# A change to a kernel

A Trainium2 kernel in Tile. Each change is traced through the code before it is run; then its result is given, and at the end why.

## The inputs

From the reference program:

~~~python
kernel_name = 'mk_gnn_preln_d1_gnn_r8_bad59f'
def setup_inputs(seed: int=0):
    np.random.seed(seed)
    _w = jnp.asarray
    def _rec_inputs():
        import jax
        import jax.numpy as jnp
        _gk = jax.random.key(seed)
        x = -0.0003713 + 1 * jax.random.normal(jax.random.fold_in(_gk, 1), (12500, 256), jnp.float32)
        src = jax.random.randint(jax.random.fold_in(_gk, 2), (200000,), 0, 12500, jnp.int32)
        dst = jnp.minimum((12500 * jax.random.uniform(jax.random.fold_in(_gk, 3), (200000,)) ** 2.0).astype(jnp.int32), 99999)
        _o = jnp.argsort(dst, stable=True)
        src = src[_o]
        dst = dst[_o]
        return (x, src, dst)
    x, src, dst = _rec_inputs()
    def _L0_gnn_setup():
        import jax, jax.numpy as jnp
        import numpy as np
        N, HID, HEADS = (6250, 256, 8)
        D = HID // HEADS
        E = 100000
        def _gnn_layer(x, edge_index, Wq, bq, Wk, bk, Wv, bv, Wskip, bskip, gamma, beta):
            n = x.shape[0]
            src, dst = (edge_index[0], edge_index[1])
            q = (x @ Wq + bq).reshape(n, HEADS, D)
            k = (x @ Wk + bk).reshape(n, HEADS, D)
            v = (x @ Wv + bv).reshape(n, HEADS, D)
            logits = jnp.einsum('ehd,ehd->eh', q[dst], k[src]) / jnp.sqrt(jnp.float32(D))
            seg_max = jax.ops.segment_max(logits, dst, num_segments=n)
            expv = jnp.exp(logits - seg_max[dst])
            denom = jax.ops.segment_sum(expv, dst, num_segments=n)
            attn = expv / denom[dst]
            agg = jax.ops.segment_sum(attn[:, :, None] * v[src], dst, num_segments=n)
            out = agg.reshape(n, HID) + (x @ Wskip + bskip)
            h = jax.nn.gelu(out, approximate=False)
            y = x + h
            mu = jnp.mean(y, axis=-1, keepdims=True)
            var = jnp.var(y, axis=-1, keepdims=True)
            return (y - mu) / jnp.sqrt(var + 1e-05) * gamma + beta
        key = jax.random.key(seed)
        ks = jax.random.split(key, 12)
        s = 0.02
        x = jax.random.normal(ks[0], (N, HID), dtype=jnp.float32)
        edge_index = jax.random.randint(ks[1], (2, E), 0, N, dtype=jnp.int64)
        Wq = jax.random.normal(ks[2], (HID, HID), dtype=jnp.float32) * s
        bq = jnp.zeros((HID,), dtype=jnp.float32)
        Wk = jax.random.normal(ks[3], (HID, HID), dtype=jnp.float32) * s
        bk = jnp.zeros((HID,), dtype=jnp.float32)
        Wv = jax.random.normal(ks[4], (HID, HID), dtype=jnp.float32) * s
        bv = jnp.zeros((HID,), dtype=jnp.float32)
        Wskip = jax.random.normal(ks[5], (HID, HID), dtype=jnp.float32) * s
        bskip = jnp.zeros((HID,), dtype=jnp.float32)
        gamma = jnp.ones((HID,), dtype=jnp.float32)
        beta = jnp.zeros((HID,), dtype=jnp.float32)
        return {'x': x, 'edge_index': edge_index, 'Wq': Wq, 'bq': bq, 'Wk': Wk, 'bk': bk, 'Wv': Wv, 'bv': bv, 'Wskip': Wskip, 'bskip': bskip, 'gamma': gamma, 'beta': beta}
    _L0_gnn_all = _L0_gnn_setup()
    _L0_gnn_in = {k: v for k, v in _L0_gnn_all.items() if k in ('Wq', 'bq', 'Wk', 'bk', 'Wv', 'bv', 'Wskip', 'bskip', 'gamma', 'beta')}
    del _L0_gnn_all
    return {'x': x, 'src': src, 'dst': dst, 'L0_gnn_Wq': _L0_gnn_in['Wq'], 'L0_gnn_bq': _L0_gnn_in['bq'], 'L0_gnn_Wk': _L0_gnn_in['Wk'], 'L0_gnn_bk': _L0_gnn_in['bk'], 'L0_gnn_Wv': _L0_gnn_in['Wv'], 'L0_gnn_bv': _L0_gnn_in['bv'], 'L0_gnn_Wskip': _L0_gnn_in['Wskip'], 'L0_gnn_bskip': _L0_gnn_in['bskip'], 'L0_gnn_gamma': _L0_gnn_in['gamma'], 'L0_gnn_beta': _L0_gnn_in['beta']}
~~~

## The kernel

This version passes the check below. Parts that the changes do not touch are left out, as marked.

~~~python
import bisect
import math
from contextlib import ExitStack
import concourse.bass as bass
import concourse.tile as tile
from concourse import mybir
from concourse._compat import with_exitstack
# ... lines 8 to 13 stand in the diff
AF = mybir.ActivationFunctionType
OP = mybir.AluOpType
AX = mybir.AxisListType
SP = mybir.EngineType.SP
ACT = mybir.EngineType.Activation
PE = mybir.EngineType.PE
DVE = mybir.EngineType.DVE
# ... lines 21 to 23 left out
P = 128
HEADS = 8
BIG = 1.0e38
OFF = 1 << 20
EPS = 1e-5
S = 8
K = 3
CH = K * P
WN = 64
NARROW = {0: 0, 2: 32, 1: 64, 3: 96}
WNN = 32
USED = {WNN: 30, WN: 60}
FIN_FIRST, WALKED = 15, 47
HALF = P // 2
SURE = 51
DENSE = 16
SKIP = 6128
FIRST = 72
RUNS = (16, 7, 6, 5, 5, 4, 4, 4, 4, 3, 3, 3, 3, 3, 3, 3)
ROUNDS = ((0, 4), (4, 8), (8, 12), (12, 16))
# ... lines 44 to 49 stand in the diff
NOWHERE = 96.0
IN_RANGE = "every node's number in the tables made on the chip is clamped to the list of nodes"
@with_exitstack
def gnn_kernel(ctx: ExitStack, tc: tile.TileContext, x, src, dst, Wq, bq, Wk, bk, Wv, bv,
               Wskip, bskip, gamma, beta, out):
    nc = tc.nc
    N, HID = x.shape
    E = src.shape[0]
# ... lines 58 to 60 left out
    KV = 2 * HID
    NBLK = N // P + 1
# ... lines 63 to 66 left out
    consts = ctx.enter_context(tc.tile_pool(name="consts", bufs=1))
    h_tab = dram.tile([NP + WN, HID], F32, name="h_tab")
    kv_tab = dram.tile([NP, KV], F32, name="kv_tab")
    ident = consts.tile([P, P], F32, name="ident")
    make_identity(nc, ident)
# ... lines 72 to 86 left out
    def pieces(b3, b, scale):
        with tc.tile_pool(name="pcs", bufs=1) as pool:
# ... lines 89 to 94 left out
            nc.gpsimd.tensor_scalar(left[:, 0, :], b, scale, None, op0=OP.mult)
# ... lines 96 to 112 left out
    def transposed(pool, psum, h):
        ps = psum.tile([P, KC, P], F32, name="ps_t")
        for c in range(KC):
            nc.tensor.transpose(ps[:, c, :], h[:, c * P:(c + 1) * P], ident)
        hT = pool.tile([P, KC, P], F32, name="hT")
        return hT, nc.scalar.copy(hT, ps)
# ... lines 119 to 128 left out
    def project(plan, check):
# ... lines 130 to 135 left out
        def aside(zero, biases):
# ... lines 137 to 141 left out
            for i, (b3, scale) in enumerate(((b_q3, qscale), (b_s3, 1.0), (b_o3, 1.0))):
                yield from pieces(b3, biases[:, i, :], scale)
# ... lines 144 to 148 left out
        with tc.tile_pool(name="proj_c", bufs=1) as cpool, \
                tc.tile_pool(name="proj", bufs=2) as pool, \
                tc.tile_pool(name="proj_ps", bufs=2, space=PSUM) as psum:
# ... lines 152 to 188 left out
            def normalise(i):
# ... lines 190 to 194 left out
                nc.scalar.activation(h_of[g][:, b, :], x_in[g][:, b, :], AF.Relu,
                                     scale=nr[:, b, 1:2], bias=nr[:, b, 0:1])
# ... lines 197 to 201 left out
            def turn(i):
                ps = psum.tile([P, KC, P], F32, name="ps_t")
                h = h_of[group[i]][:, i - starts[group[i]], :]
                for c in range(KC):
                    nc.tensor.transpose(ps[:, c, :], h[:, c * P:(c + 1) * P], ident)
                hT = pool.tile([P, KC, P], F32, name="hT", bufs=4)
                nc.scalar.copy(hT, ps)
# ... lines 209 to 214 left out
            zero = cpool.tile([WN, HID], F32, name="zero")
# ... lines 216 to 223 left out
            for _ in range(WARM):
                nc.tensor.transpose(warm[:, 0, :], ident, ident)
            measured = summed = counted = scaled = normalised = ahead = 0
            rooted, waiting, full, ends = [], [], [], [a + n for a, n in zip(starts, sizes)]
            filler, rest = aside(zero, biases), 0
# ... lines 229 to 257 left out
            rest = next(plan)
            for i in range(NBLK):
# ... lines 260 to 283 left out
                hT = turned.pop(i)
# ... lines 285 to 315 left out
                if rest < 0:
                    rest += 1
                    next(check, None)
                else:
                    rest -= 1
                if rest == 0:
                    rest = next(plan, NBLK)
# ... lines 323 to 327 left out
    def queries(q_tab):
        with tc.tile_pool(name="qry", bufs=2) as pool, \
                tc.tile_pool(name="qry_ps", bufs=2, space=PSUM) as psum:
            for b in range(NBLK):
# ... lines 332 to 340 left out
                nc.scalar.copy(q, ps)
                nc.sync.dma_start(q_tab[b * P:(b + 1) * P, :], q)
    def finish(pool, psum, n, xt, sums, weights, h, b_s, bet, o):
# ... lines 344 to 362 left out
        for b in range(n):
            nc.scalar.activation(o[:, b, :], o[:, b, :], AF.Identity, scale=rstd[:, b:b + 1],
# ... lines 365 to 369 left out
    NST = next(n for n in range(K, P)
               if S * ((n - 1) * (CH - 1) + KL * P - 1) >= E - SKIP + ROOM)
    HOLDS = (NST - 1) * (CH - 1) + KL * P - 1
# ... lines 373 to 381 left out
    near = pl.tile([6 * S, S * WN], BF16, name="near")
    near_n = pl.tile([6 * S, 4 * WNN + 4 * WN], BF16, name="near_n")
    e_tab = dram.tile([NST, 6 * S, CH], BF16, name="e_tab")
    pen_tab = dram.tile([NST, 2, S, CH + 1], BF16, name="pen_tab")
    run_tab = dram.tile([P, SIDE * sum(RUNS) + P], F32, name="run_tab")
    cnt_tab = dram.tile([P, NBLK, DENSE], I16, name="cnt_tab")
    with tc.tile_pool(name="pln", bufs=1) as pool, tc.tile_pool(name="pln_e", bufs=1) as ep, \
            tc.tile_pool(name="pln_ps", bufs=1, space=PSUM) as psum:
        with tc.manual_schedule():
            project(*make_plan(tc, pool, ep, psum, src, dst, N, HOLDS, NST, NT, dram, ident,
# ... lines 392 to 394 left out
    with tc.If(fits > 0) as branch:
        table = dram.tile([S, NT, SUMS], F32, name="table")
        walk_streams(tc, N, HID, NST, KL, many, ident, idx, d0_row, slot_row, near, near_n, e_tab, pen_tab,
                     h_tab, kv_tab, table, x, out, w_q, w_s, one_row, b_q3, b_s3, b_o3,
                     gam, beta, eps, run_tab, cnt_tab, own, Wk, bk, Wv, bv)
    with branch.Else():
# ... lines 401 to 403 left out
        walk_partitions(tc, src, dst, N, NP, HID, ident, flag, q_tab, kv_tab, gtab, dram)
        with tc.tile_pool(name="gfin", bufs=2) as pool, \
                tc.tile_pool(name="gfin_c", bufs=1) as cpool, \
                tc.tile_pool(name="gfin_ps", bufs=2, space=PSUM) as psum:
# ... lines 408 to 438 left out
def fetch_edges(nc, t, a, E, C):
    full, rest = divmod(E, C)
# ... lines 441 to 443 left out
    if rest:
        nc.gpsimd.dma_start(t[full:full + 1, :rest], a[full * C:].rearrange("(p c) -> p c", p=1))
# ... lines 446 to 457 left out
def make_plan(tc, pool, ep, psum, src, dst, N, HOLDS, NST, NT, dram, ident, flag, idx, d0_row,
              slot_row, e_tab, pen_tab, run_tab, own):
    nc = tc.nc
    E = src.shape[0]
    D = P * own.shape[1] // HEADS
    STEP = CH - 1
    SPARE = S * HOLDS - (E - SKIP)
    NR = sum(RUNS)
    C = -(-max(E, SKIP + (S - 1) * HOLDS + STEP * NST + 1) // P)
# ... lines 467 to 483 left out
    ones = pool.tile([P, CH], BF16, name="row_ones")
# ... lines 485 to 499 left out
    step = pool.tile([NST, 1], F32, name="step")
    nc.gpsimd.iota(step, pattern=[[0, 1]], base=0, channel_multiplier=STEP,
                   allow_small_or_imprecise_dtypes=True)
    slot = pool.tile([NST, CH], F32, name="slot_n")
    nc.gpsimd.iota(slot, pattern=[[1, CH]], base=0, channel_multiplier=0,
# ... lines 505 to 518 left out
    sch = pool.tile([NST + 2, S, CH], I32, name="sch", tag="sch")
    nc.gpsimd.memset(sch[NST:], 0)
    d = ep.tile([P, C + 1], F32, name="chk_d")
    def check():
        nc.scalar.copy(d[:, C:], nxt_i)
        for a in range(0, C, C // 3):
            nc.scalar.copy(d[:, a:min(C, a + C // 3)], dst_i[:, a:min(C, a + C // 3)])
# ... lines 526 to 532 left out
    def plan():
# ... lines 534 to 551 left out
        less = pool.tile([P, DENSE + 1, FIRST], BF16, name="less", tag="dch")
        part = pool.tile([P, DENSE + 1], BF16, name="part")
# ... lines 554 to 582 left out
        ps = psum.tile([P, DENSE + 1], F32, name="ps_w")
# ... lines 584 to 596 left out
        at = pool.tile([NST, S], F32, name="at_f")
# ... lines 598 to 725 left out
        def tables():
# ... lines 727 to 729 left out
            pen = pool.tile([NST, S, CH + 1], BF16, name="pen", tag="sch")
            nc.vector.memset(pen[:, :, 0:1], -BIG)
            nc.vector.memset(pen[:, :, CH:], -BIG)
            for s in range(S):
                nc.vector.tensor_tensor(pen[:, s, 1:CH], u[:, s, 1:], u[:, s, :CH - 1],
# ... lines 735 to 740 left out
            yield from each(pen[:, :, 1:CH], pen[:, :, 1:CH], AF.Identity, BIG, low_pen)
# ... lines 742 to 750 left out
            one = row(1)
            for s in range(S):
                nc.vector.tensor_tensor(one[:, s], sf[:, s], nought[:, s], op=OP.subtract)
                if s % 2:
                    yield 1
            stored(1, one)
            for r in (3, 4):
                stored(r, ones[:NST, None, :].to_broadcast([NST, S, CH]))
# ... lines 759 to 763 left out
        sf_wide = pool.tile([NST + 2, S, CH], F32, name="sf", tag="dch")
        sf = sf_wide[:NST]
        for s in range(S + 4):
            if s < S:
                nc.scalar.copy(sf_wide[:, s], sch[:, s])
            if s >= 4:
                ps = psum.tile([P, K, NST + 2], F32, name="ps_i")
                for j in range(K):
                    nc.tensor.transpose(ps[:, j, :], sf_wide[:, s - 4, j * P:(j + 1) * P],
                                        ident[:NST + 2, :NST + 2])
# ... lines 774 to 778 left out
        line = pool.tile([1, 3, S], F32, name="line")
# ... lines 780 to 796 left out
        for i, w in enumerate((WNN, WN)):
# ... lines 798 to 810 left out
        F = NST * S
# ... lines 812 to 829 left out
        nc.vector.tensor_scalar(full, done, float(P), None, op0=OP.is_ge)
# ... lines 831 to 842 left out
        one = pool.tile([1, F], F32, name="one", tag="ge_t")
        nc.vector.memset(one, 1.0)
        gvu = ep.tile([1, 3, F], F32, name="gvu", tag="hd")
        yield from spend(1)
        nc.vector.tensor_tensor_scan(gvu[:, 0], one, more_b, 0.0, op0=OP.mult, op1=OP.add)
# ... lines 848 to 868 left out
        ps = psum.tile([2, P], F32, name="ps_w")
        nc.tensor.transpose(ps, worst, ident)
# ... lines 871 to 874 left out
        nc.tensor.transpose(ps1, both, ident[:2, :2])
# ... lines 876 to 907 left out
        ps = psum.tile([1, 3, P], F32, name="ps_w")
        for i in range(3):
            nc.tensor.transpose(ps[:, i, :], k[:, 5 + i:6 + i], ident)
# ... lines 911 to 926 left out
def make_near(tc, near, near_n):
    nc = tc.nc
    wide = S * WN
    with tc.tile_pool(name="near", bufs=1) as pool:
# ... lines 931 to 944 left out
        for out, cols in ((near, wide), (near_n, near_n.shape[1])):
            shape = [6 * S, cols]
            n = pool.tile(shape, F32, name="near_m")
            if cols == wide:
                iota(n, [[0, S], [1, WN]])
                for s, at in NARROW.items():
                    lo = s * WN + at % WN
                    rest = s * WN + (at + WNN) % WN
                    iota(n[:, lo:lo + WNN], [[1, WNN]])
                    nc.gpsimd.memset(n[:, rest:rest + WNN], NOWHERE)
            else:
                iota(n[:, :P], [[0, 4], [1, WNN]], -1)
                iota(n[:, P:], [[0, 4], [1, WN]], -1)
# ... lines 958 to 968 left out
            if cols == wide:
                iota(grp, [[1, S], [0, WN]])
            else:
                for s, at in NARROW.items():
                    iota(grp[:, at:at + WNN], [[0, WNN]], s)
                iota(grp[:, P:], [[1, 4], [0, WN]], 4)
# ... lines 975 to 985 left out
            if cols < wide:
                ends = pool.tile([6 * S, 1], F32, name="near_e")
                nc.gpsimd.tensor_sub(ends, pick[:, 3:4], pick[:, 5:6])
                for a, w in ((0, WNN), (P, WN)):
                    first = slice(a, a + 4 * w, w)
# ... lines 991 to 993 left out
def walk_streams(tc, N, HID, NST, KL, many, ident, idx, d0_row, slot_row, near, near_n, e_tab, pen_tab, h_tab,
# ... lines 995 to 997 left out
    KV = kv_tab.shape[1]
# ... lines 999 to 1005 left out
    NB2 = (h_tab.shape[0] - WN) // (2 * P)
    NR = sum(RUNS)
# ... lines 1008 to 1013 left out
    def keep(ins):
        before = latest.get(ins.ins.engine)
        if before is not None:
            behind(ins, before)
        latest[ins.ins.engine] = ins.ins.name
        return ins
# ... lines 1020 to 1026 left out
    class Pair:
# ... lines 1028 to 1069 left out
        def turn(self):
            ps = self.ps_h()
            for b in range(2):
                for c in range(KC):
                    self.keep(nc.tensor.transpose(ps[:, b, c, :], self.h[:, b, c * P:(c + 1) * P],
                                                  ident))
            self.hT = self.pool.tile([P, 2, KC, P], F32, name="hT", bufs=1)
            self.keep(nc.scalar.copy(self.hT, ps))
# ... lines 1078 to 1082 left out
        def skip(self, part=None):
            if not part:
                self.ps = self.ps_o()
                self.keep(nc.tensor.matmul(self.ps, one_row, twice(b_s3), start=True, stop=False,
                                           skip_group_check=True))
            for b in range(2) if part is None else (part,):
                for c in range(KC):
                    self.keep(nc.tensor.matmul(self.ps[:, b, :], self.hT[:, b, c, :], w_s[:, c, :],
                                               start=False, stop=False, skip_group_check=True))
        def add(self):
            for b in range(2):
                self.keep(nc.tensor.matmul(self.ps[:, b, :], ident, self.o[:, b, :], start=False,
                                           stop=True, skip_group_check=True))
# ... lines 1096 to 1115 left out
        def normal(self):
            for b in range(2):
                self.keep(nc.scalar.activation(self.g[:, b, :], self.g[:, b, :], AF.Identity,
                                               scale=self.rstd[:, b:b + 1],
# ... lines 1120 to 1136 left out
        def shifted(self):
            self.xb = hot_ps.tile([P, 2, HID], F32, name="ps_hot")
            self.keep(nc.tensor.matmul(self.xb, one_row, twice(b_o3), start=True, stop=False,
                                       skip_group_check=True))
            for b in range(2):
                self.keep(nc.tensor.matmul(self.xb[:, b, :], ident, self.x[:, b, :], start=False,
                                           stop=True, skip_group_check=True))
        def scale(self, first=nc.vector, then=nc.vector):
# ... lines 1145 to 1162 left out
    class Half(Pair):
# ... lines 1164 to 1197 left out
        def store(self, part, queue=nc.sync):
            self.put(self.rows_of(out, self.nodes[part]), self.parts(self.y)[part], queue)
    rest = []
    with ExitStack() as es:
        def pool_of(name, bufs, **kw):
            return es.enter_context(tc.tile_pool(name=name, bufs=bufs, **kw))
        one = pool_of("wk1", 1)
        gath = pool_of("gath", 6)
        early = pool_of("early", 3)
        hold = pool_of("hold", 2)
        hot = pool_of("hot", 2)
        work = pool_of("work", 2)
        fin = pool_of("fin", 2)
        qe_ps = pool_of("qe_ps", 2, space=PSUM)
        hot_ps = pool_of("hot_ps", 2, space=PSUM)
        xt_ps = pool_of("xt_ps", 1, space=PSUM)
        ag_ps = pool_of("ag_ps", 1, space=PSUM)
        ones = one.tile([P, 1], F32, name="ones")
# ... lines 1216 to 1221 stand in the diff
        low = one.tile([P, P], BF16, name="low")
        less_b = one.tile([P, 1], F32, name="less_b")
        nc.vector.memset(pin, BIG)
        wden = []
        for i in range(2):
            t = one.tile([P, S, HEADS], F32, name=f"wden{i}")
# ... lines 1228 to 1231 left out
        dummy = one.tile([1, 2], F32, name="dummy")
# ... lines 1233 to 1237 left out
        step = [dict() for _ in range(NST + 3)]
        def where(s):
            return (0, NARROW[s], WNN) if s in NARROW else (s // 2 - 1, s % 2 * WN, WN)
        def prefetch(c):
            g = step[c]
            g["et"] = early.tile([6 * S, CH], BF16, name="et")
            keep(nc.sync.dma_start(g["et"], e_tab[c]))
        def penalties(c):
            g = step[c]
            g["pen"] = early.tile([P, CH + 1], BF16, name="pen", bufs=2)
            keep(nc.sync.dma_start(g["pen"], bass.AP(
                tensor=pen_tab.tensor, offset=pen_tab.offset + c * 2 * S * (CH + 1),
                ap=[[CH + 1, 2 * S], [0, HEADS], [1, CH + 1]])))
        def windows(c):
            hw = step[c]["hw"] = hold.tile([P, 3, HID], F32, name="hw")
# ... lines 1253 to 1261 left out
        def turn_windows(c, part):
            g = step[c]
            tiles = (range(1), range(1, 3))[part]
            ps = hot_ps.tile([P, 2, KC, P], F32, name="ps_hot")[:, :len(tiles)]
            for r, i in enumerate(tiles):
                for k in range(KC):
                    keep(nc.tensor.transpose(ps[:, :, k, r::2] if part else ps[:, 0, k, :],
                                             g["hw"][:, i, k * P:(k + 1) * P], ident))
            turns(latest[PE], (1, 2)[part])
            g["hwT"] = hold.tile([P, 2, KC, P], F32, name="hwT", bufs=1)[:, :len(tiles)]
# ... lines 1272 to 1281 stand in the diff
            for b in range(n):
                for k in range(KC):
# ... lines 1284 to 1290 stand in the diff
                ins = nc.gpsimd.indirect_dma_start(
                    out=t[:, s, :], out_offset=None, in_=kv_tab[:, :],
                    in_offset=bass.IndirectOffsetOnAxis(ap=idx[:, s, j, c:c + 1], axis=0))
                if s == 0 and behind:
                    tc.add_manual_dep(ins.ins, behind, mybir.DependencyInfo(
                        mybir.DependencyClass.Sync, mybir.DependencyReason.DATA),
                        reason="turn of the gathers")
            step[c].setdefault("kv", []).append(t)
        waiting = []
# ... lines 1300 to 1306 left out
        def turns(behind, n=1):
            for _ in range(n):
                if waiting:
                    gather_row(*waiting.pop(0), behind)
        def gather_next(c, j):
            if c + 2 < NST and j < tiles_of(c + 2):
                t = gath.tile([P, S, KV], F32, name="kv")
                step[c + 2].setdefault("kv", []).append(t)
# ... lines 1315 to 1321 stand in the diff
            turns(latest[PE], (1, 0, 0, 2)[i])
            keep(nc.scalar.activation(step[c]["to_e"][:, i, :], ps[:, :CH], AF.Relu, scale=-1.0,
                                      bias=ones))
        def hot_n(c, j):
            n = near_n.shape[1]
            if j == 0:
                step[c]["to_n"] = (hot.tile([P, K, n], F32, name="to_n", bufs=1) if c < NST - 1
                                   else done[0].spare(n)[:, None, :])
            ps = hot_ps.tile([P, S * WN], F32, name="ps_hot")[:, :n]
            keep(nc.tensor.matmul(ps, step[c]["et"][:, j * P:(j + 1) * P], near_n, start=True,
                                  stop=True))
            turns(latest[PE], (1, 0, 1)[j])
            keep(nc.scalar.activation(step[c]["to_n"][:, j, :], ps, AF.Relu, scale=-1.0,
                                      bias=ones))
        def spread(c, j, half):
# ... lines 1337 to 1347 stand in the diff
            g = step[c]
            assert all(row[1:3] != (c, j) for row in waiting)
            k = g["kv"][j][:, 4 * half:4 * half + 4, :HID].rearrange("p (a b) d -> p a b d", a=2)
            keep(nc.vector.tensor_tensor(k, g["qe", half].rearrange("p b a d -> p a b d"), k,
                                         op=OP.mult))
        def total(c, j):
# ... lines 1354 to 1364 left out
        def turn(c, j):
# ... lines 1366 to 1370 left out
            keep(nc.tensor.transpose(g["xt"][:SH, j * P:(j + 1) * P], g["L"][:, j, :], ident))
            turns(latest[PE], (2, 2, 1)[j])
            if j == 0:
                keep(nc.scalar.copy(g["xt"][:SH, 0:1],
                                    low0 if c == 0 else step[c - 1]["M"][:, CH - 1:]))
        def maxima(c):
# ... lines 1377 to 1379 left out
            M = g["M"] = work.tile([SH, CH], F32, name="M", bufs=1)[:, :n]
            W = g["W"] = work.tile([SH, CH], F32, name="W", bufs=1)[:, :n]
# ... lines 1382 to 1386 left out
        def turn_back(c):
            g = step[c]
            for j in range(tiles_of(c)):
                keep(nc.tensor.transpose(weight(c, j), g["W"][:, j * P:(j + 1) * P],
                                         ident[:SH, :SH]))
        def products(c):
            step[c]["vw"] = [work.tile([P, S, SUMS], F32, name="vw", bufs=K) for _ in range(K)]
        def weights(c, streams=slice(0, S)):
# ... lines 1395 to 1397 left out
            keep(nc.scalar.copy(wden[c % 2][0:1, streams],
                                g["kv"][0][0:1, streams, HID - HEADS:HID]))
            for j in range(1, tiles_of(c)):
                keep(nc.scalar.copy(g["vw"][j][:, :, :HEADS],
                                    weight(c, j).rearrange("p (s h) -> p s h", s=S)))
        def weigh(c, j, streams=slice(0, S), engine=None):
# ... lines 1404 to 1418 left out
        def add_up(c, i, tiles=range(K)):
            g = step[c]
            streams = [s for s in range(S) if where(s)[0] == i]
            if tiles[0] == 0 and i == 0 and c > NST - 3:
                g["ps", i] = (bank(2)() if c == NST - 2 else logits)[:, :SUMS]
            elif tiles[0] == 0:
                g["ps", i] = (hot_ps.tile([P, 2 * HID], F32, name="ps_hot")
                              if i == 1 or i == 2 and c > NST - 3 else
                              ag_ps.tile([P, 2 * HID], F32, name="ps_a"))[:, :SUMS]
            ps = g["ps", i]
            for j in tiles:
                for s in streams:
                    _, at, w = where(s)
                    keep(nc.tensor.matmul(ps[at:at + w, :],
                                          g["to_n"][:, j, i * P + at:i * P + at + w],
                                          g["vw"][j][:, s, :], start=j == 0,
                                          stop=j == tiles_of(c) - 1, skip_group_check=True))
            if tiles[-1] < tiles_of(c) - 1:
# ... lines 1437 to 1443 left out
            def kept():
                keep(nc.scalar.copy(g["sums"][:, i, :], ps))
            def carried(s, copy=nc.scalar.copy):
                at = where(s)[1]
                keep(copy(step[c + 1]["kv"][0][0:1, s, HID - HEADS:], ps[at:at + 1, :]))
# ... lines 1449 to 1470 left out
        rest = due[NST]
        extra = [m for m in rest if m >= SURE]
        rest = [m for m in rest if m < SURE]
# ... lines 1474 to 1490 left out
        def counted(tiles):
            cnt = work.tile([P, NB2 * 2, DENSE], I16, name="cnt", tag="sums_w", bufs=1)
            for lo, hi in ROUNDS:
                ps = ag_ps.tile([P, 2 * HID], F32, name="ps_a")[:, :(hi - lo) * 2 * NB2]
                for n in range(lo, hi):
                    first = sum(RUNS[:n])
                    for r in range(first, first + RUNS[n]):
                        t = tiles[r // FOUR]
                        if t is None:
                            yield r // FOUR
                            t = tiles[r // FOUR]
                        keep(nc.tensor.matmul(
                            ps[:, (n - lo) * 2 * NB2:(n - lo + 1) * 2 * NB2],
                            t[:, r % FOUR, :P], t[:, r % FOUR, P:], start=r == first,
                            stop=r == first + RUNS[n] - 1, skip_group_check=True))
                keep(nc.scalar.copy(cnt[:, :, lo:hi].rearrange("p b n -> p n b"),
                                    ps.rearrange("p (n b) -> p n b", n=hi - lo)))
            keep(nc.sync.dma_start(cnt_tab, cnt))
        def dense_keys():
# ... lines 1510 to 1515 left out
            keep(nc.scalar.activation(low, ident, AF.Copy, scale=-BIG))
            yield
            ps = hot_ps.tile([P, KC, DENSE], F32, name="ps_hot")
            for k in range(KC):
                keep(nc.tensor.transpose(ps[:, k, :], h0[:, k * P:(k + 1) * P],
                                         ident[:DENSE, :DENSE]))
            h0T = fin.tile([P, KC, DENSE], F32, name="h0T", tag="h")
            keep(nc.scalar.copy(h0T, ps))
            yield
            ps = hot_ps.tile([P, KC, KC, P], F32, name="ps_hot")
            for j in range(KC):
                for k in range(KC):
                    keep(nc.tensor.transpose(ps[:, j, k, :], wk[:, k, j * P:(j + 1) * P], ident))
            wkT = fin.tile([P, KC, KC, P], F32, name="wkT", tag="hT", bufs=1)
            keep(nc.scalar.copy(wkT, ps))
            yield
            ps = hot_ps.tile([P, KC, DENSE], F32, name="ps_hot")
            for j in range(KC):
                cols = slice(j * P, (j + 1) * P)
                keep(nc.tensor.matmul(ps[:, j, :], b_q3[:, cols], one_row[:, :DENSE], start=True,
                                      stop=False, skip_group_check=True))
                for k in range(KC):
                    keep(nc.tensor.matmul(ps[:, j, :], w_q[:, k, cols], h0T[:, k, :], start=False,
                                          stop=k == KC - 1, skip_group_check=True))
# ... lines 1540 to 1546 left out
            for k in range(KC):
                for j in range(KC):
                    keep(nc.tensor.matmul(ps[:, k, :], wkT[:, j, k, :],
                                          q0[:, j].rearrange("p h n -> p (h n)"), start=j == 0,
                                          stop=j == KC - 1, skip_group_check=True))
            for j in range(KC):
                keep(nc.tensor.matmul(ps[:, KC, 0:1], q0[:, j].rearrange("p h n -> p (h n)"),
                                      bk_t[:, j:j + 1], start=j == 0, stop=j == KC - 1,
                                      skip_group_check=True))
            keep(nc.scalar.copy(keys, ps[:, :KC, :]))
            keep(nc.scalar.activation(less_b, ps[:, KC, 0:1], AF.Identity, scale=-1.0))
            keep(nc.vector.memset(acc, 0.0))
            yield
        class Dense:
# ... lines 1561 to 1578 left out
            def turn(self):
                ps = hot_ps.tile([P, KC, 2, P], F32, name="ps_hot")
                for k in range(KC):
                    for b in range(2):
                        keep(nc.tensor.transpose(ps[:, k, b, :],
                                                 self.h[:, b, k, :P], ident))
                keep(nc.scalar.copy(self.room[:, 0:4, P:P + 1],
                                    ones[:, None, :].to_broadcast([P, 4, 1])))
                keep(nc.scalar.activation(
                    self.off.rearrange("p b (h n) -> p b h n", h=HEADS),
                    self.cnt[:, :, None, :].to_broadcast([P, 2, HEADS, DENSE]), AF.Relu, scale=-1.0,
                    bias=ones))
                keep(nc.scalar.copy(self.hT, ps.rearrange("p k b n -> p k (b n)")))
            def logits(self):
                ps = hot_ps.tile([P, 2 * P], F32, name="ps_hot")
                for b in range(2):
                    keep(nc.tensor.matmul(
                        ps[:, b * P:(b + 1) * P],
                        self.off[:, b, :], low, start=True, stop=False, skip_group_check=True))
                for k in range(KC):
                    keep(nc.tensor.matmul(ps, keys[:, k, :], self.hT[:, k, :], start=False,
                                          stop=k == KC - 1, skip_group_check=True))
                keep(nc.scalar.activation(self.p, ps, AF.Identity, scale=-1.0, bias=less_b))
            def top(self):
                keep(nc.vector.tensor_reduce(self.least, self.seen, AX.X, OP.min))
            def exps(self):
                keep(nc.scalar.activation(self.seen, self.seen, AF.Exp, scale=-1.0,
                                          bias=self.least))
            def back(self):
                self.ps = hot_ps.tile([P, 2, P], F32, name="ps_hot")
                for b in range(2):
                    keep(nc.tensor.transpose(self.ps[:, b, :], self.p[:, b * P:(b + 1) * P],
                                             ident))
# ... lines 1612 to 1624 left out
        def dense_rows(c):
# ... lines 1626 to 1633 left out
            for k in range(KC):
                keep(nc.tensor.transpose(ps[:, k, :], acc[:, k, :P], ident))
            keep(nc.tensor.transpose(ps[0:1, KC, :], acc[:, 0, P:], ident))
            keep(nc.scalar.copy(z, ps[:, :KC, :].rearrange("p k n -> p (k n)")))
            keep(nc.scalar.copy(den, ps[0:1, KC, :]))
            yield
            ps = hot_ps.tile([P, SUMS], F32, name="ps_hot")[:DENSE]
            for h in range(HEADS):
                cols, at = slice(HEADS + h * D, HEADS + (h + 1) * D), slice(h * DENSE, (h + 1) * DENSE)
                own_cols = slice(h * D, (h + 1) * D)
                keep(nc.tensor.matmul(ps[:, cols], den[:, at], b_v[:, own_cols], start=True,
                                      stop=False, skip_group_check=True))
                for k in range(KC):
                    keep(nc.tensor.matmul(ps[:, cols], z[:, k * P + h * DENSE:k * P + (h + 1) * DENSE],
                                          wv[:, k, own_cols], start=False, stop=k == KC - 1,
                                          skip_group_check=True))
                keep(nc.tensor.matmul(ps[:, h:h + 1], den[:, at], ones[0:1, :], start=True,
                                      stop=True, skip_group_check=True))
            keep(nc.scalar.copy(row, ps[:, HEADS:]))
            keep(nc.scalar.copy(weight, ps[:, :HEADS]))
# ... lines 1654 to 1669 left out
        tiles = [None] * -(-NR // FOUR)
        counts = counted(tiles)
        def count(upto):
            nonlocal_next = count.next
            while nonlocal_next is not None and nonlocal_next < upto:
                tiles[nonlocal_next] = marks(runs, nonlocal_next)
                nonlocal_next = next(counts, None)
            count.next = nonlocal_next
        count.next = next(counts)
        for i in range(S // 2):
            hot_e(0, i)
        count(4)
# ... lines 1682 to 1687 stand in the diff
            spread(0, 0, half)
        count(12)
# ... lines 1690 to 1695 stand in the diff
        for i in range(S // 2):
            hot_e(1, i)
        gather(1, 0, latest[ACT])
        for j in range(K - 1):
            for half in range(2):
                times(0, j, half)
                spread(0, j + 1, half)
            count(len(tiles) if j else 16)
# ... lines 1704 to 1708 left out
        assert len(rest) == 4
        done, banks = [], {}
        def room(i, parts=2):
            if i % 2 == 0:
                room.tile = gath.tile([P, S, KV], F32, name="kv").rearrange("p s d -> p (s d)")
            half = S * KV // parts
            return room.tile[:, i % 2 * half:i % 2 * half + half]
# ... lines 1716 to 1727 left out
        def places(k, most, engines=(SP,)):
            if not rest:
                return []
            assert rest == list(range(rest[0], rest[0] + len(rest)))
            values = loaded(slot_row[0:1, rest[0]:rest[0] + len(rest), k:k + 2], most, keep, engines)
# ... lines 1733 to 1739 left out
        for c in range(NST - 1):
# ... lines 1741 to 1763 left out
            if c == NST - 2:
                for half in range(2):
                    times(c, K - 1, half)
                    spread(c + 1, 0, half)
# ... lines 1768 to 1790 left out
                if before and c < NST - 2:
                    before.scale()
# ... lines 1793 to 1803 left out
                if c == NST - 2:
                    for half in range(2):
                        times(c + 1, 0, half)
# ... lines 1807 to 1832 left out
            if before:
                before.scale()
# ... lines 1835 to 1891 left out
            spread(c + 1, K - 1, 0)
            queries(c + 2, 0)
            total(c + 1, 1)
            weigh(c, 1)
            gather_next(c, 1)
            if pair:
# ... lines 1898 to 1903 stand in the diff
            turn_windows(c + 2, 1)
            if c + 3 < NST:
                prefetch(c + 3)
            if pair:
                pair.gelu()
            next(ending, None)
            turn(c + 1, 1)
            if pair:
                pair.stats()
            if pair:
                table_of(AF.Sqrt)
                pair.root()
# ... lines 1916 to 1921 stand in the diff
            add_up(c, 0, range(K - 1))
            penalties(c + 2)
            hot_e(c + 2, 3)
            before, pair = pair, pair_next
            if c > 1:
                step[c - 2] = None
        assert not waiting
        assert all(next(e, None) is None for e in (making, ending)) and count.next is None
# ... lines 1930 to 1932 left out
        halves = slice(0, S // 2), slice(S // 2, S)
# ... lines 1934 to 1936 left out
        before.scale(nc.gpsimd, nc.gpsimd)
# ... lines 1938 to 2024 left out
        if extra:
            def held(ins):
                return keep(ins) if ins.ins.engine in (SP, ACT) else ins
            with tc.If(many > 0):
                for n, m in enumerate(extra):
# ... lines 2030 to 2034 left out
                    for stage in (p.turn, p.skip, p.divisors, p.divide, p.add, p.gelu,
                                  p.stats, p.root, p.factors, p.normal, p.shifted, p.scale):
# ... lines 2037 to 2040 left out
        for p in (older, early_two[0], last[0], early_two[1], last[1]):
# ... lines 2042 to 2046 left out
            else:
                p.inverse()
                p.placed()
                for part in range(2 if p is older else 4):
                    p.store(part, nc.sync if p is older else nc.gpsimd)
# ... lines 2052 to 2060 left out
        for p in last:
            p.inverse()
            p.placed()
            for part in range(4):
                p.store(part, nc.sync if p is last[0] or part == 3 else nc.scalar)
def walk_partitions(tc, src, dst, N, NP, HID, ident, flag, q_tab, kv_tab, table, dram):
    nc = tc.nc
    E = src.shape[0]
    KV = kv_tab.shape[1]
# ... lines 2070 to 2072 left out
    T = 8
    C = -(-E // (P * T)) * T
    NCHUNK = C // T
    NBLK = NP // P
# ... lines 2077 to 2083 left out
    with tc.tile_pool(name="zero", bufs=1) as pool:
# ... lines 2085 to 2095 left out
    with tc.If(unsorted > 0):
        sort_edges(tc, src_i, dst_i, sorted_d, ident, NBLK)
    same = edge.tile([P, C], F32, name="same")
    slot = edge.tile([P, C], I32, name="slot")
    label = edge.tile([P, 2], F32, name="label")
    with tc.tile_pool(name="prep", bufs=1) as pool:
# ... lines 2102 to 2139 left out
    for c in range(NCHUNK):
        if c + 2 < NCHUNK:
            gather(c + 2)
        qt, kvt = loaded.pop(c)
        X = small.tile([P, HEADS, T + 1], F32, name="X")
        if c:
            nc.scalar.copy(X[:, :, 0], prev_m[:, :, T])
# ... lines 2147 to 2152 left out
        nc.scalar.activation(
            pen[:, :SC].rearrange("p (h t) -> p h t", h=HEADS)[:, :, 1:],
            same[:, None, c * T:(c + 1) * T].to_broadcast([P, HEADS, T]), AF.Copy,
            scale=BIG, bias=-BIG)
# ... lines 2157 to 2177 left out
        nc.scalar.copy(a4[:, :, :, D], w3)
        nc.scalar.copy(A[:, 1:, SUMS:], M[:, :, 1:].rearrange("p h t -> p t h"))
# ... lines 2180 to 2192 left out
    with tc.tile_pool(name="mrg", bufs=1) as pool, \
            tc.tile_pool(name="mrg_ps", bufs=1, space=PSUM) as psum:
# ... lines 2195 to 2201 left out
        part = (firsts, prev_a[:, T, :])
        labT = pool.tile([P, 2, P], F32, name="labT")
        ps = psum.tile([P, 2, P], F32, name="ps_lab")
        for j in range(2):
            nc.tensor.transpose(ps[:, j, :], label[:, j:j + 1].to_broadcast([P, P]), ident)
# ... lines 2207 to 2214 left out
        for j in range(2):
            mT = psum.tile([P, HEADS, P], F32, name="ps_m")
            for h in range(HEADS):
                nc.tensor.transpose(mT[:, h, :],
                                    part[j][:, SUMS + h:SUMS + h + 1].to_broadcast([P, P]), ident)
# ... lines 2220 to 2225 left out
        for i in range(2):
            nc.vector.tensor_max(fac[:, i], best[:, i, 0], best[:, i, 1])
            nc.vector.tensor_sub(fac[:, i], part[i][:, SUMS:], fac[:, i])
        nc.scalar.activation(fac, fac, AF.Exp)
        for i in range(2):
            nc.vector.tensor_mul(heads(scaled[:, i]), heads(part[i][:, :SUMS]),
                                 fac[:, i, :, None].to_broadcast([P, HEADS, D + 1]))
        tri = pool.tile([P, 2, P], F32, name="tri")
        step = pool.tile([P, P], F32, name="step")
        nc.gpsimd.iota(step, pattern=[[-1, P]], base=0, channel_multiplier=1,
                       allow_small_or_imprecise_dtypes=True)
# ... lines 2237 to 2239 left out
        before = pool.tile([P, 2, P], F32, name="before")
# ... lines 2241 to 2260 left out
def sort_edges(tc, src_i, dst_i, sorted_d, ident, nblk):
    nc = tc.nc
    C = dst_i.shape[1]
    with tc.tile_pool(name="srt", bufs=1) as one, tc.tile_pool(name="srt2", bufs=2) as two, \
            tc.tile_pool(name="srt_ps", bufs=1, space=PSUM) as psum:
        lane = one.tile([P, P], F32, name="lane")
        nc.gpsimd.iota(lane, pattern=[[1, P]], base=0, channel_multiplier=0,
                       allow_small_or_imprecise_dtypes=True)
        step = one.tile([P, P], F32, name="s_step")
        nc.gpsimd.iota(step, pattern=[[1, P]], base=0, channel_multiplier=-1,
                       allow_small_or_imprecise_dtypes=True)
        above = one.tile([P, P], F32, name="above")
        below = one.tile([P, P], F32, name="below")
        nc.vector.tensor_scalar(above, step, 0.0, None, op0=OP.is_gt)
        nc.vector.tensor_scalar(below, step, 0.0, None, op0=OP.is_lt)
        ones = one.tile([P, P], F32, name="ones")
        nc.vector.memset(ones, 1.0)
        part = one.tile([P, C], I32, name="part")
        d = one.tile([P, C], F32, name="s_d")
        lo = one.tile([P, C], F32, name="lo")
        hi = one.tile([P, C], F32, name="hi")
        nc.vector.tensor_copy(d, dst_i)
        nc.vector.tensor_scalar(part, dst_i, P - 1, None, op0=OP.bitwise_and)
        nc.vector.tensor_copy(lo, part)
        nc.vector.tensor_scalar(part, dst_i, P.bit_length() - 1, None, op0=OP.arith_shift_right)
        nc.vector.tensor_copy(hi, part)
        base = one.tile([P, nblk], F32, name="base")
# ... lines 2288 to 2304 left out
        nc.tensor.matmul(ps_a, above, base, start=True, stop=True)
        nc.tensor.matmul(ps_b, ones, base, start=True, stop=True)
        tot = one.tile([P, nblk], F32, name="tot")
        cum = one.tile([P, nblk], F32, name="cum")
# ... lines 2309 to 2312 left out
        with tc.For_i(0, C, 1) as i:
# ... lines 2314 to 2317 left out
            nc.tensor.transpose(ps_t[:, 0, :], hl, ident)
            nc.tensor.transpose(ps_t[:, 1, :], dcol.to_broadcast([P, P]), ident)
            hlT = two.tile([P, P], F32, name="hlT")
            nc.scalar.copy(hlT, ps_t[:, 0, :])
# ... lines 2322 to 2330 left out
            at = two.tile([P, 1], I32, name="at")
# ... lines 2332 to 2339 left out
        both = one.tile([P, C, 2], I32, name="both")
# ... lines 2341 to 2364 left out
~~~

## The check

Each version is built for the chip and then run in the instruction-level simulator with its race detector on. The run must end, and the outputs must be finite and agree with the reference within bounds. A version can fail by a data race, a semaphore race, a deadlock, NaN or inf, wrong values, a read of memory that it has not written, or a refusal by the build. The simulator fills memory that was never written with NaN and refuses most reads of bytes that still belong to an earlier tile. Tile gives a tile its slot at its first write; tiles of one tag take their slots in the order in which the code first writes them, while other ready work may be reordered; a deadlock over slots is found when the kernel is built.

## Change 1, to the kernel above

~~~diff
--- before.py
+++ after.py
@@ -8,6 +8,7 @@
 from concourse.bass import ds
 from concourse.masks import make_identity
 F32 = mybir.dt.float32
+F32R = mybir.dt.float32r
 BF16 = mybir.dt.bfloat16
 I16 = mybir.dt.int16
 I32 = mybir.dt.int32
@@ -44,6 +45,7 @@
 SIDE, FOUR = 2, 4
 ONCE = (2, 51)
 START, WARM = 4, 18
+QBUFS = 1, 2
 LANDED, GATHERED, ASIDE, LATER = 2, 4, 12, 14
 PAD = 127.0
 ROOM = 128
@@ -1216,6 +1218,8 @@
         nc.vector.memset(ones, 1.0)
         low0 = one.tile([SH, 1], F32, name="low0")
         nc.vector.memset(low0, -BIG)
+        less = one.tile([P, P], F32R, name="less")
+        nc.scalar.activation(less, ident, AF.Copy, scale=-1.0)
         pin = one.tile([P, 2 * P + 2], F32, name="pin")
         keys = one.tile([P, KC, P], F32, name="keys")
         acc = one.tile([P, KC, P + 1], F32, name="acc")
@@ -1272,10 +1276,8 @@
             keep(nc.scalar.copy(g["hwT"], ps))
         def queries(c, part):
             g = step[c]
-            if part == 0:
-                g["qw"] = hold.tile([P, 3, HID], F32, name="qw")
-            tiles = (slice(0, 1), slice(1, 3))[part]
-            n = tiles.stop - tiles.start
+            n = part + 1
+            g["qw", part] = hold.tile([P, 2, n, HID], F32R, name=f"qw{part}", bufs=QBUFS[part])
             ps = hot_ps.tile([P, 2, HID], F32, name="ps_hot")[:, :n]
             keep(nc.tensor.matmul(ps, one_row, twice(b_q3, n), start=True, stop=False,
                                   skip_group_check=True))
@@ -1284,7 +1286,14 @@
                     keep(nc.tensor.matmul(ps[:, b, :], g["hwT"][:, b, k, :], w_q[:, k, :],
                                           start=False, stop=k == KC - 1, skip_group_check=True))
             turns(latest[PE], (0, 1)[part])
-            keep(nc.scalar.copy(g["qw"][:, tiles, :], ps))
+            keep(nc.scalar.copy(g["qw", part][:, 0], ps))
+            g["rest"] = ps
+        def remainders(c, part):
+            g = step[c]
+            ps = g.pop("rest")
+            keep(nc.tensor.matmul(ps, less, g["qw", part][:, 0], start=False, stop=True,
+                                  skip_group_check=True))
+            keep(nc.scalar.copy(g["qw", part][:, 1], ps))
         def gather(c, j, behind=None):
             t = gath.tile([P, S, KV], F32, name="kv")
             for s in range(S):
@@ -1315,7 +1324,7 @@
                 waiting.extend((t, c + 2, j, s) for s in range(S))
         def hot_e(c, i):
             if i == 0:
-                step[c]["to_e"] = hot.tile([P, S // 2, CH], F32, name="to_e")
+                step[c]["to_e"] = hot.tile([P, S // 2, CH], F32R, name="to_e")
             ps = hot_ps.tile([P, S * WN], F32, name="ps_hot")
             keep(nc.tensor.matmul(ps[:, :CH], near[:, i * P:(i + 1) * P], step[c]["et"],
                                   start=True, stop=True))
@@ -1337,11 +1346,13 @@
             g = step[c]
             ps = qe_ps.tile([P, 2, 2, HID], F32, name="ps_qe")
             for a in range(2):
-                for b in range(2):
-                    r = slice(b * WN, (b + 1) * WN)
-                    keep(nc.tensor.matmul(ps[:, b, a, :],
-                                          g["to_e"][r, 2 * half + a, j * P:(j + 1) * P],
-                                          g["qw"][r, (half + a) * half, :], start=True, stop=True))
+                for i in range(2):
+                    for b in range(2):
+                        r = slice(b * WN, (b + 1) * WN)
+                        keep(nc.tensor.matmul(ps[:, b, a, :],
+                                              g["to_e"][r, 2 * half + a, j * P:(j + 1) * P],
+                                              g["qw", half][r, i, a * half, :], start=i == 0,
+                                              stop=i == 1))
             g["qe", half] = ps
             turns(latest[PE], ((1, 1), (1, 2), (1, 1))[j][half])
         def times(c, j, half):
@@ -1682,6 +1693,7 @@
         for part in range(2):
             turn_windows(0, part)
             queries(0, part)
+            remainders(0, part)
         gather(0, 1, latest[ACT])
         count(8)
         for half in range(2):
@@ -1690,6 +1702,7 @@
         for part in range(2):
             turn_windows(1, part)
             queries(1, part)
+            remainders(1, part)
         for j in range(2, K):
             gather(0, j, latest[ACT])
         windows(2)
@@ -1898,6 +1911,7 @@
                 pair.add()
             next(making, None)
             hot_e(c + 2, 0)
+            remainders(c + 2, 0)
             ahead = dense(c + 1)
             if ahead:
                 ahead.load()
@@ -1916,6 +1930,7 @@
                 table_of(AF.Exp)
             queries(c + 2, 1)
             hot_e(c + 2, 1)
+            remainders(c + 2, 1)
             next(making, None)
             spread(c + 1, K - 1, 1)
             hot_e(c + 2, 2)
~~~

### Trace

1. The diff, in order.
 - `F32R` and `QBUFS = 1, 2` are added as names.
 - `less` is a new `[P, P]` F32R tile in pool `one`, written by ACT as minus `ident`.
 - `queries`: the single `qw` `[P, 3, HID]` (pool `hold`, 2 bufs) becomes `qw0` `[P, 2, 1, HID]` with 1 buf and `qw1` `[P, 2, 2, HID]` with 2 bufs. Its `ps_hot` tile is kept in `g["rest"]`.
 - `remainders` is new: a PE matmul of `less` onto that `ps_hot`, then an ACT copy into index 1.
 - `hot_e`: `to_e` becomes F32R.
 - `spread`: each product becomes two accumulated matmuls, over index `i`.
 - Prologue: `remainders(0, part)` and `remainders(1, part)` follow their queries.
 - Loop: `remainders(c + 2, 0)` follows `hot_e(c + 2, 0)`, and `remainders(c + 2, 1)` follows `hot_e(c + 2, 1)`.

2. Operands of `remainders`. `less` is 128x128. The moving operand is `qw[:, 0]`, with 256 elements for part 0 and 512 for part 1, and `ps` has the same shape and fits one 2 KiB bank. Both operands are F32R and both come from an ACT write. `less` is written in the setup, before any query. The shapes and the first writer check out.

3. Arithmetic of `remainders`. Is the query sum still accumulating when `less` is applied? `start=False` clears no has_written bits, and the Trainium skill's page on PSUM says that `last_mm` has no effect on them. The bits set by `one_row` and the projection still stand, and another tile's `start` clears only its own bank. The bank becomes q minus rounded q, which ACT then copies. The copy into index 0 reads `ps` before the new matmul writes it, and that matmul also reads the copy's result. The value is right.

4. `spread`, bank by bank. `ps_qe` is `[P, 2, 2, HID]`, so b picks the bank (512 fp32) and a picks the 256-column half. Order for a = 0: (i0,b0), (i0,b1), (i1,b0), (i1,b1); then a = 1. Would the start for a = 1 in bank b wipe a partial sum? Both matmuls of a = 0 in that bank have been issued by then, and PE matmuls complete in program order. Row tile 0 writes only bank b = 0 and row tile 64 only bank b = 1, so two row tiles never share a bank.

5. Indices. Old: `(half + a) * half` gives 0, 0 for half 0 and 1, 2 for half 1. New: `a * half` gives 0, 0 into `qw0` and 0, 1 into `qw1`. These are the same windows.

6. `ps_hot`, 2 slots, in the loop. `queries(c + 2, 0)` now holds one slot until `remainders(c + 2, 0)`. Between them come `next(making, None)` and `hot_e(c + 2, 0)`. Does a third tile get stuck? Slots come from a free pool. The printed temporary tiles of `dense_keys`, if that is `making`, are each read before the next one, so one free slot serves them in turn. Where `ps_o` lives is not printed. This point stays open, without a proven fault.

7. Slots of `qw0` in the loop. In iteration c the code has `spread(c + 1, K - 1, 0)` and directly after it `queries(c + 2, 0)`. The last read of `qw0` of step c+1 precedes the first write for step c+2, so one buffer suffices. For part 1, `queries(c + 2, 1)` precedes `spread(c + 1, K - 1, 1)`, so two tiles live at once, matching the 2.

8. Slots of `qw0` in the prologue, with K = 3:
 - `queries(0, 0)`: ACT writes `qw0` of step 0, taking the only slot.
 - `remainders(0, 0)` reads it and writes its index 1.
 - `spread(0, 0, 0)` and `spread(0, 0, 1)`: the first reads `qw0` of step 0.
 - `turn_windows(1, 0)`, `queries(1, 0)`: `g["qw", 0]` of step 1, name `qw0`, `bufs=QBUFS[0]` = 1. Its first write is `keep(nc.scalar.copy(g["qw", part][:, 0], ps))`.
 - `remainders(1, 0)`: a PE matmul that reads this copy.
 - Only afterwards, under `for j in range(K - 1)`, come `times(0, j, half)` and `spread(0, j + 1, half)`, that is `spread(0, 1, 0)` and `spread(0, 2, 0)`. Both read `step[0]["qw", 0]`.

 The slot is released only after every reader of step 0's tile, the last being `spread(0, 2, 0)`. The copy of `queries(1, 0)` needs that release.

9. Can the later spreads run ahead of the blocked copy? `keep` places each instruction behind the previous one of its engine: `before = latest.get(ins.ins.engine)`, `behind(ins, before)`. The body of `behind` is not printed, but its use in `keep` is ordering. On PE, `remainders(1, 0)` precedes `spread(0, 1, 0)`. So:
 - the ACT copy of `queries(1, 0)` waits for `spread(0, 2, 0)` to free `qw0`;
 - `spread(0, 2, 0)` on PE stands behind `remainders(1, 0)`;
 - `remainders(1, 0)` waits for the ACT copy.

 This is a closed cycle. ACT closes a second one: the `hot_e(1, i)` activations also stand behind the blocked copy, and the matmuls of `hot_e(1, i)` come before `spread(0, 1, 0)` on PE and need those activations to free `ps_hot` slots.

10. Did the old code have this cycle? Its `qw` had the pool's 2 bufs, so steps 0 and 1 lived together in the prologue. For `qw1` the 2 buffers still allow that. Only part 0 breaks.

11. SBUF space. The old `qw` took 3 KiB x 2 = 6 KiB per partition. The new tiles take 2 KiB + 2 x 4 KiB = 10 KiB, plus 0.5 KiB for `less`. Growth is 4.5 KiB, and the total cannot be formed from the printed lines.

12. Weighing. The arithmetic, the banks and the loop's buffers hold up. The prologue needs two live `qw0` tiles with one slot, and the order on PE leaves no schedule that frees it. This is certain on every schedule that keeps that order, and a deadlock over slots shows when the kernel is built. A space refusal and the `ps_hot` question are only possible. The forecast is a deadlock.

Verdict before the run: it deadlocks (chance of passing: 4 in 100).

### Result

The version deadlocked.

~~~text
DeadlockException: Deadlock detected!
Tile qw0_2664 (needed by I-2669, InstTensorCopy from kernel.py::1289) is waiting for a slot of tag 'qw0' (without tag= or offset=, a tile's tag is its name) of pool 'hold' (bufs=1); all of that tag's slots are held by qw0_2533.
If the tiles on a line above must be live at the same time, raise bufs= for their tag or give some of them another tag.
  line 2376, in kernel: with _tile.TileContext(nc) as tc:
~~~

## Trying a fix

Steps 8 and 9 found it: `qw0_2664` is step 1's tile, I-2669 its first copy (line 1289), and `qw0_2533` step 0's tile in the only slot. Step 1's queries must follow `spread(0, 2, 0)`; that needs no extra SBUF.

~~~diff
--- before.py
+++ after.py
@@ -1700,8 +1700,4 @@
             spread(0, 0, half)
         count(12)
-        for part in range(2):
-            turn_windows(1, part)
-            queries(1, part)
-            remainders(1, part)
         for j in range(2, K):
             gather(0, j, latest[ACT])
@@ -1715,4 +1711,9 @@
                 spread(0, j + 1, half)
             count(len(tiles) if j else 16)
+            if j == K - 2:
+                for part in range(2):
+                    turn_windows(1, part)
+                    queries(1, part)
+                    remainders(1, part)
             gather(1, j + 1, latest[PE])
             total(0, j)
~~~

Both late readers of step 0's `qw0` now precede step 1's first write on PE, so one slot suffices; `qw1` keeps two. `hwT` and `hw` keep their order of use, and `windows(2)` needs only step 0's released `hw` slot. No tile grows. A read of step 1's queries in the lines left out after the loop still follows. The SBUF total and a hidden second `ps_hot` fault remain possible, but a pass is likelier. Chance of passing: 74 in 100.

The patched version passed the check.

The run confirms the order for the simulator; the patched version was not run on a chip. The patch cures the fault and keeps the whole change. It gives up preparing step 1's queries ahead of step 0's later spreads. A second `qw0` slot, 2 KiB more, is another place to mend; whether the space suffices cannot be told from the printed lines. The forecast speaks of "step 1's first write on PE", but that write is an ACT copy; what follows the late readers on PE is the matmuls that feed it. The forecast guessed at the left-out lines after the loop.

## Why change 1 failed

Tiles of one tag that must be live at the same time need as many slots of that tag, or some of them need another tag; the message itself gives this rule. Before the change, `qw` took the 2 buffers of pool `hold`, so the tiles of steps 0 and 1 could live together in the prologue. With one slot, the next tile's first write waits for the last read of the one before. That read must therefore not stand, in the order in which `keep` chains an engine's instructions, behind an instruction that waits for this write.

On a chip. The build stops while the instructions are being ordered, so no program exists and nothing reaches a chip.

The trace in hindsight. Steps 8 and 9 decided it and hold; step 9 rests in part on the body of `behind`, which is not printed.

Recounted, step 11 holds: 6 KiB before, 2 + 8 = 10 KiB after, plus 0.5 KiB for `less`, so 4.5 KiB of growth. The patched version keeps these sizes and was accepted, which settles the space doubt. Its pass also settles step 6: the `ps_hot` slot held from `queries` to `remainders` causes no deadlock there.

To carry over. When a change gives a tile its own tag with fewer buffers, compare the first write of each next tile with the last read of the one before, in the prologue as well as in the steady loop. One slot can suffice in the loop and still deadlock where the prologue prepares the next step ahead of the last reads.
